# A change to a kernel

A Trainium2 kernel in Tile for eight cores. Each change is traced through the code before it is run; then its result is given, and at the end why.

## The reference

~~~python
import numpy as np
import jax
import jax.numpy as jnp
def _softmax(x, axis=-1):
    return jax.nn.softmax(x, axis=axis)
def _gelu(x):
    return jax.nn.gelu(x, approximate=True)
def _silu(x):
    return jax.nn.silu(x)
def _sigmoid(x):
    return jax.nn.sigmoid(x)
def _layernorm(x, axis=-1, eps=1e-05):
    m = jnp.mean(x, axis=axis, keepdims=True)
    v = jnp.var(x, axis=axis, keepdims=True)
    return (x - m) / jnp.sqrt(v + eps)
def _scatter_add(tgt, idx, src, axis=0):
    return tgt.at[idx].add(src)
def _segment_sum(src, seg, n):
    return jax.ops.segment_sum(src, seg, n)
kernel_name = 'mk_seq_postln_d1_jaxref_r8_d5901f'
def setup_float32(seed: int=0):
    np.random.seed(seed)
    _w = jnp.asarray
    def _L0_attn_setup():
        import jax, jax.numpy as jnp
        import numpy as np
        import math
        B, T, C = (2, 256, 256)
        NH, L = (16, 128)
        key = jax.random.key(0)
        ks = jax.random.split(key, 7)
        s = 0.02
        return {'x': jax.random.normal(ks[0], (B, T, C), dtype=jnp.float32), 'W_lat': jax.random.normal(ks[1], (C, L), dtype=jnp.float32) * s, 'b_lat': jnp.zeros((L,), dtype=jnp.float32), 'W_d': jax.random.normal(ks[2], (C, NH * L), dtype=jnp.float32) * s, 'b_d': jnp.zeros((NH * L,), dtype=jnp.float32), 'W_proj': jax.random.normal(ks[3], (NH * L, C), dtype=jnp.float32) * s, 'b_proj': jnp.zeros((C,), dtype=jnp.float32)}
    _L0_attn_in = _L0_attn_setup()
    def _L0_ffn_setup():
        import jax, jax.numpy as jnp
        import numpy as np
        B, S, D, DFF = (4, 512, 256, 1024)
        CAPACITY_FACTOR = 0.5
        K = int(CAPACITY_FACTOR * S)
        key = jax.random.key(0)
        ks = jax.random.split(key, 5)
        hidden_states = jax.random.normal(ks[0], (B, S, D), dtype=jnp.float32)
        router_weight = jax.random.normal(ks[1], (D,), dtype=jnp.float32) * 0.02
        router_bias = jnp.zeros((1,), dtype=jnp.float32)
        w1 = jax.random.normal(ks[2], (D, DFF), dtype=jnp.float32) * (1.0 / np.sqrt(D))
        b1 = jnp.zeros((DFF,), dtype=jnp.float32)
        w2 = jax.random.normal(ks[3], (DFF, D), dtype=jnp.float32) * (1.0 / np.sqrt(DFF))
        b2 = jnp.zeros((D,), dtype=jnp.float32)
        return {'hidden_states': hidden_states, 'router_weight': router_weight, 'router_bias': router_bias, 'w1': w1, 'b1': b1, 'w2': w2, 'b2': b2}
    _L0_ffn_in = _L0_ffn_setup()
    _d = {'L0_attn_x': _L0_attn_in['x'], 'L0_attn_W_lat': _L0_attn_in['W_lat'], 'L0_attn_b_lat': _L0_attn_in['b_lat'], 'L0_attn_W_d': _L0_attn_in['W_d'], 'L0_attn_b_d': _L0_attn_in['b_d'], 'L0_attn_W_proj': _L0_attn_in['W_proj'], 'L0_attn_b_proj': _L0_attn_in['b_proj'], 'L0_ffn_router_weight': _L0_ffn_in['router_weight'], 'L0_ffn_router_bias': _L0_ffn_in['router_bias'], 'L0_ffn_w1': _L0_ffn_in['w1'], 'L0_ffn_b1': _L0_ffn_in['b1'], 'L0_ffn_w2': _L0_ffn_in['w2'], 'L0_ffn_b2': _L0_ffn_in['b2']}
    _x0 = _d['L0_attn_x']
    _d['L0_attn_x'] = jax.random.normal(jax.random.fold_in(jax.random.key(0), 1), (2, 512, 256), dtype=_x0.dtype)
    del _x0
    return _d
def reference_float32(L0_attn_x, L0_attn_W_lat, L0_attn_b_lat, L0_attn_W_d, L0_attn_b_d, L0_attn_W_proj, L0_attn_b_proj, L0_ffn_router_weight, L0_ffn_router_bias, L0_ffn_w1, L0_ffn_b1, L0_ffn_w2, L0_ffn_b2):
    def _L0_attn_ref(x, W_lat, b_lat, W_d, b_d, W_proj, b_proj):
        import jax, jax.numpy as jnp
        import numpy as np
        import math
        B, T, C = (2, 256, 256)
        NH, L = (16, 128)
        Bx, Tx, Cx = x.shape
        k = x @ W_lat + b_lat
        q = (x @ W_d + b_d).reshape(Bx, Tx, NH, L)
        q = jnp.transpose(q, (0, 2, 1, 3))
        scale = 1.0 / math.sqrt(L)
        att = jnp.einsum('bhtl,bsl->bhts', q, k) * scale
        causal = jnp.tril(jnp.ones((Tx, Tx), dtype=bool))
        att = jnp.where(causal[None, None], att, -jnp.inf)
        att = jax.nn.softmax(att, axis=-1)
        y = jnp.einsum('bhts,bsl->bhtl', att, k)
        y = jnp.transpose(y, (0, 2, 1, 3)).reshape(Bx, Tx, NH * L)
        return y @ W_proj + b_proj
    def _L0_ffn_ref(hidden_states, router_weight, router_bias, w1, b1, w2, b2):
        import jax, jax.numpy as jnp
        import numpy as np
        B, S, D, DFF = (4, 512, 256, 1024)
        CAPACITY_FACTOR = 0.5
        K = int(CAPACITY_FACTOR * S)
        b, s, d = hidden_states.shape
        scores = jnp.einsum('bsd,d->bs', hidden_states, router_weight) + router_bias[0]
        top_scores, indices = jax.lax.top_k(scores, K)
        weights = jax.nn.sigmoid(top_scores)
        selected = jnp.take_along_axis(hidden_states, indices[:, :, None], axis=1)
        h = jax.nn.gelu(jnp.einsum('bkd,df->bkf', selected, w1) + b1)
        processed = jnp.einsum('bkf,fd->bkd', h, w2) + b2
        weighted = processed * weights[:, :, None]
        flat = hidden_states.reshape(b * s, d)
        flat_idx = (indices + jnp.arange(b)[:, None] * s).reshape(-1)
        out = flat.at[flat_idx].add(weighted.reshape(b * K, d))
        return out.reshape(b, s, d)
    x = L0_attn_x
    x = _layernorm(x + _L0_attn_ref(x, L0_attn_W_lat, L0_attn_b_lat, L0_attn_W_d, L0_attn_b_d, L0_attn_W_proj, L0_attn_b_proj), axis=-1)
    x = _layernorm(x + _L0_ffn_ref(x, L0_ffn_router_weight, L0_ffn_router_bias, L0_ffn_w1, L0_ffn_b1, L0_ffn_w2, L0_ffn_b2), axis=-1)
    return x
_drawn_inputs = setup_float32
def setup_float32(seed=0):
    import zlib
    import numpy as np
    out = dict(_drawn_inputs(seed))
    spreads = {'L0_attn_b_lat': (0.0, 0.1),
     'L0_attn_b_d': (0.0, 2.0),
     'L0_attn_b_proj': (0.0, 0.1),
     'L0_ffn_b1': (0.0, 0.596),
     'L0_ffn_b2': (0.0, 0.411)}
    factors = {'L0_attn_W_d': 6.639}
    for name, (base, spread) in spreads.items():
        noise = np.random.default_rng([zlib.crc32(name.encode()), seed]).standard_normal(out[name].shape)
        drawn = base * np.exp(spread * noise) if base else spread * noise
        out[name] = jnp.asarray(drawn.astype(out[name].dtype))
    for name, factor in factors.items():
        out[name] = (out[name] * factor).astype(out[name].dtype)
    return out
def setup_inputs():
    return {k: jnp.asarray(v).astype(jnp.bfloat16) for k, v in setup_float32(0).items()}
def reference(**inputs):
    out = reference_float32(**{k: v.astype(jnp.float32) for k, v in inputs.items()})
    return jax.tree.map(lambda v: v.astype(jnp.bfloat16), out)
~~~

## The kernel

This version passes the check below.

~~~python
import math
import ml_dtypes
import numpy as np
import concourse.bass as bass
from concourse import mybir
from concourse.libnrt import PhysicalAddress, get_dma_mask_from_physical, logical_to_physical_core_id
BF = mybir.dt.bfloat16
F32 = mybir.dt.float32
I32 = mybir.dt.int32
ALU = mybir.AluOpType
ACT = mybir.ActivationFunctionType
SCALE = 1.0 / math.sqrt(128.0)
TINY = float(np.finfo(np.float32).tiny)
EPS = 1e-5
ALL_OK = 0x45800000
SAFE = 1e15
def input_shard_spec():
    return {"L0_attn_x": ("core_a", None, None)}
def kernel(tc, ins, outs):
    nc = tc.nc
    x, w_lat, b_lat = ins["L0_attn_x"], ins["L0_attn_W_lat"], ins["L0_attn_b_lat"]
    w_d, b_d = ins["L0_attn_W_d"], ins["L0_attn_b_d"]
    w_proj, b_proj = ins["L0_attn_W_proj"], ins["L0_attn_b_proj"]
    rw, rb = ins["L0_ffn_router_weight"], ins["L0_ffn_router_bias"]
    w1, b1, w2, b2 = ins["L0_ffn_w1"], ins["L0_ffn_b1"], ins["L0_ffn_w2"], ins["L0_ffn_b2"]
    out = outs[0]
    groups = [list(range(8))]
    NT = 224 + 32 + 6
    tab = np.zeros((8, 128, NT), np.float32)
    s = np.arange(128)[:, None]
    j = np.arange(32)[None, :]
    for pid in range(8):
        c = pid % 4
        tab[pid, :, 96:128] = s == 4 * j + c
        tab[pid, :, 224:256] = (s - 4 * j) <= c
        tab[pid, :, 256] = c
        tab[pid, :, 257:261] = pid // 4
    tab_d = nc.inline_tensor(tab.astype(ml_dtypes.bfloat16).reshape(8 * 128, NT), name="tab")
    pid_a = nc.scalar.partition_id()
    with (
        tc.manual_schedule(),
        tc.sbuf_pool(name="const", bufs=1) as cp,
        tc.sbuf_pool(name="work", bufs=1) as wp,
        tc.sbuf_pool(name="ring", bufs=2) as rp,
        tc.psum_pool(name="ps", bufs=1) as pp,
    ):
        def bank(name, shape, dt=F32):
            return pp.tile([128] + shape, dt, name=name)
        x_sb = cp.tile([128, 4, 256], BF, name="x_sb")
        x_src = x[0].rearrange("(k s) d -> s k d", s=128)
        for k in range(0, 4, 2):
            nc.sync.dma_start(out=x_sb[:, k : k + 2, :], in_=x_src[:, k : k + 2, :])
        idi = cp.tile([128, 128], I32, name="idi")
        nc.gpsimd.iota(idi[:], [[1, 128]], base=0, channel_multiplier=-1)
        ident = cp.tile([128, 128], BF, name="ident")
        wl = cp.tile([128, 2, 128], BF, name="wl")
        nc.sync.dma_start(out=wl[:], in_=w_lat.rearrange("(k p) l -> p k l", p=128))
        tb = cp.tile([128, NT], BF, name="tb")
        nc.scalar.dma_start(out=tb[:], in_=tab_d[bass.ds(pid_a * 128, 128), :])
        brow = cp.tile([32, 128], BF, name="brow")
        nc.gpsimd.dma_start(out=brow[0:16, :], in_=b_d.rearrange("(h l) -> h l", l=128))
        nc.gpsimd.dma_start(out=brow[16:17, :], in_=b_lat.rearrange("(o l) -> o l", o=1))
        rowp = cp.tile([128, 256], BF, name="rowp")
        nc.gpsimd.memset(rowp[:], 0.0)
        nc.gpsimd.dma_start(out=rowp[0:1, :], in_=b_proj.rearrange("(o l) -> o l", o=1))
        wd = cp.tile([128, 2, 2048], BF, name="wd")
        wd_src = w_d.rearrange("(k p) n -> p k n", p=128)
        nc.sync.dma_start(out=wd[:, :, 0:512], in_=wd_src[:, :, 0:512])
        nc.sync.dma_start(out=wd[:, :, 512:1024], in_=wd_src[:, :, 512:1024])
        nc.sync.dma_start(out=wd[:, :, 1024:2048], in_=wd_src[:, :, 1024:2048])
        wpj = cp.tile([128, 16, 256], BF, name="wpj")
        wp_src = w_proj.rearrange("(h p) n -> p h n", p=128)
        nc.sync.dma_start(out=wpj[:, 0:8, :], in_=wp_src[:, 0:8, :])
        nc.sync.dma_start(out=wpj[:, 8:16, :], in_=wp_src[:, 8:16, :])
        w1s = cp.tile([128, 2, 1024], BF, name="w1s")
        w2s = cp.tile([128, 8, 256], BF, name="w2s")
        mask = tb[:, 224:256]
        dum = cp.tile([128, 512], BF, name="dum")
        nc.vector.memset(dum[:], 0.0)
        d1 = cp.tile([128, 1], F32, name="d1")
        nc.vector.memset(d1[:], 0.0)
        nc.vector.tensor_scalar(ident[:], idi[:], 0, None, ALU.is_equal)
        nc.scalar.activation(d1[:], d1[:], ACT.Exp)
        def spin(n, w=512):
            pw = bank("yt", [512])
            for _ in range(n):
                nc.tensor.matmul(pw[:, 0:w], lhsT=dum[:, 0:128], rhs=dum[:, 0:w], start=True, stop=True)
        spin(17, 128)
        ones = cp.tile([128, 128], BF, name="ones")
        nc.vector.memset(ones[:], 1.0)
        kaug = cp.tile([128, 4, 129], BF, name="kaug")
        nc.vector.memset(kaug[:, :, 128:129], 1.0)
        every = [wp.tile([128, 8, 256], BF, name=f"every{i}") for i in range(2)]
        for i in range(2):
            nc.vector.memset(every[i][:], 0.0)
        PT = []
        for i in range(4):
            PT.append(cp.tile([128, 16, 4, 32], BF, name=f"PT{i}"))
        rowb = cp.tile([128, 1280], BF, name="rowb")
        nc.gpsimd.memset(rowb[:], 0.0)
        nc.gpsimd.dma_start(out=rowb[0:1, 0:256], in_=b2.rearrange("(o l) -> o l", o=1))
        nc.gpsimd.dma_start(out=rowb[0:1, 256:1280], in_=b1.rearrange("(o l) -> o l", o=1))
        rwb = cp.tile([128, 256], BF, name="rwb")
        nc.gpsimd.dma_start(out=rwb[:], in_=rw.rearrange("(o d) -> o d", o=1).broadcast_to([128, 256]))
        rwk = cp.tile([128, 2], BF, name="rwk")
        nc.gpsimd.dma_start(out=rwk[:], in_=rw.rearrange("(p k) -> p k", k=2))
        rwm = cp.tile([128, 1], F32, name="rwm")
        rwc = cp.tile([128, 256], F32, name="rwc")
        rbb = cp.tile([128, 1], BF, name="rbb")
        nc.gpsimd.dma_start(out=rbb[:], in_=rb.rearrange("(o d) -> o d", o=1).broadcast_to([128, 1]))
        nc.gpsimd.memset(w1s[0:1, 0, 0:1], 0.0)
        nc.sync.dma_start(out=w1s[:], in_=w1.rearrange("(k p) n -> p k n", p=128))
        nc.sync.dma_start(out=w2s[:], in_=w2.rearrange("(k p) n -> p k n", p=128))
        eye = cp.tile([128, 128], F32, name="eye")
        nc.gpsimd.tensor_copy(eye[:], ident[:])
        tok = wp.tile([128, 4, 128], I32, name="tok")
        nc.gpsimd.iota(tok[:], [[1, 4], [-4, 128]], base=0, channel_multiplier=4)
        tokf = wp.tile([128, 4, 128], F32, name="tokf")
        nc.gpsimd.tensor_copy(tokf[:], tok[:])
        cf = wp.tile([128, 1], F32, name="cf")
        nc.gpsimd.tensor_copy(cf[:], tb[:, 256:257])
        bm = wp.tile([128, 4, 1], I32, name="bm")
        nc.gpsimd.tensor_copy(bm[:], tb[:, 257:261].unsqueeze(2))
        eps_t = wp.tile([128, 4, 128], F32, name="eps_t")
        nc.gpsimd.tensor_scalar(eps_t[:], tokf[:], cf[:, 0:1], TINY, ALU.is_lt, ALU.mult)
        qtok = wp.tile([128, 512], I32, name="qtok")
        nc.gpsimd.iota(qtok[:], [[1, 512]], base=0, channel_multiplier=-4)
        epsc = cp.tile([128, 1], F32, name="epsc")
        nc.gpsimd.memset(epsc[:, 0:1], EPS)
        xT = cp.tile([128, 2, 4, 128], BF, name="xT")
        xqT = cp.tile([128, 2, 128], BF, name="xqT")
        pxs = [bank("sA", [2, 2, 128], BF), bank("sB", [2, 2, 128], BF)]
        for i in range(2):
            for k in range(2):
                for b in range(2):
                    nc.tensor.transpose(pxs[i][:, k, b, :], x_sb[:, 2 * i + b, 128 * k : 128 * (k + 1)], ident[:])
            dst = xT[:, :, 2 * i : 2 * i + 2, :]
            if i == 0:
                nc.scalar.copy(dst, pxs[i][:])
        spin(2, 128)
        pxq = bank("yA", [2, 128])
        for k in range(2):
            for b in range(4):
                nc.tensor.matmul(
                    pxq[:, k, 32 * b : 32 * b + 32], lhsT=x_sb[:, b, 128 * k : 128 * (k + 1)], rhs=tb[:, 96:128], start=True, stop=True
                )
        for k in range(2):
            nc.vector.tensor_copy(xqT[:, k, :], pxq[:, k, :])
        nc.scalar.copy(xT[:, :, 2:4, :], pxs[1][:])
        pb = bank("yB", [32], BF)
        nc.tensor.transpose(pb[:, 0:17], brow[0:17, :], ident[0:17, 0:17])
        bcol = cp.tile([128, 17], F32, name="bcol")
        nc.vector.tensor_copy(bcol[:], pb[:, 0:17])
        qT = cp.tile([128, 16, 128], BF, name="qT")
        PQ = {}
        def emit_q(g):
            pq = bank("q" if g % 2 == 0 else "yt", [4, 128])
            for hh in range(4):
                h = 4 * g + hh
                for k in range(2):
                    nc.tensor.matmul(
                        pq[:, hh, :], lhsT=wd[:, k, 128 * h : 128 * (h + 1)], rhs=xqT[:, k, :], start=k == 0, stop=k == 1
                    )
            PQ[g] = pq
        def emit_qb(g):
            nc.vector.tensor_tensor(
                qT[:, 4 * g : 4 * g + 4, :],
                PQ.pop(g)[:],
                bcol[:, 4 * g : 4 * g + 4].unsqueeze(2).broadcast_to([128, 4, 128]),
                ALU.add,
            )
        kT = cp.tile([128, 4, 128], BF, name="kT")
        def emit_k(i):
            pk = bank(("acc", "sC")[i], [2, 128])
            for k in range(2):
                nc.tensor.matmul(pk[:], lhsT=wl[:, k, :], rhs=xT[:, k, 2 * i : 2 * i + 2, :], start=k == 0, stop=k == 1)
            nc.scalar.activation(kT[:, 2 * i : 2 * i + 2, :], pk[:], ACT.Identity, bias=bcol[:, 16:17])
        emit_k(0)
        pq0 = [bank("q", [2, 128]), bank("yA", [1, 128]), bank("yB", [1, 128])]
        for i, hh, k in ((0, 0, 0), (0, 1, 0), (0, 0, 1), (0, 1, 1), (1, 0, 0), (1, 0, 1), (2, 0, 0), (2, 0, 1)):
            h = (0, 2, 3)[i] + hh
            nc.tensor.matmul(
                pq0[i][:, hh, :], lhsT=wd[:, k, 128 * h : 128 * (h + 1)], rhs=xqT[:, k, :],
                start=k == 0 and hh == 0, stop=k == 1 and hh == (1 if i == 0 else 0), skip_group_check=True,
            )
        nc.vector.tensor_tensor(
            qT[:, 0:2, :], pq0[0][:], bcol[:, 0:2].unsqueeze(2).broadcast_to([128, 2, 128]), ALU.add
        )
        nc.vector.tensor_scalar(qT[:, 2, :], pq0[1][:, 0, :], bcol[:, 2:3], None, ALU.add)
        nc.scalar.activation(qT[:, 3, :], pq0[2][:, 0, :], ACT.Identity, bias=bcol[:, 3:4])
        emit_k(1)
        def slot(k, q):
            return (q, 3 + q, 4 + 2 * q, 12)[k]
        def emit_s(g, part):
            q4 = qT[:, 4 * g : 4 * g + 4, :]
            pt = PT[g]
            src = bank(("sA", "sB", "sC")[part], [4, (128, 96, 96)[part]])
            o = (pt[:, 0:4], pt[:, 4:7], pt[:, 8:13:2])[part]
            dst = (((0, src[:]),), ((1, src[:]),), ((2, src[:, :, 0:64]), (3, src[:, :, 64:96])))[part]
            for k, d in dst:
                nc.tensor.matmul(d, lhsT=kT[:, k, :], rhs=q4[:, :, 32 * k : 128], start=True, stop=True)
            nc.scalar.activation(
                o.rearrange("p q h m -> p h q m"), src[:].rearrange("p h (q m) -> p h q m", m=32), ACT.Exp, scale=SCALE
            )
        def emit_mask(g):
            dg = PT[g][:, 0:13:4]
            nc.vector.tensor_tensor(dg, dg, mask.unsqueeze(1).unsqueeze(1).broadcast_to([128, 4, 4, 32]), ALU.mult)
        rd = cp.tile([128, 16, 1], F32, name="rd")
        YN = {}
        YT = {}
        PY = {}
        def emit_av(g, half, name):
            pt = PT[g]
            py = bank(name, [2, 129])
            for i in range(2):
                q = 2 * half + i
                for k in range(q + 1):
                    w = pt[:, slot(k, q)].rearrange("p h m -> p (h m)")
                    nc.tensor.matmul(py[:, i, :], lhsT=w, rhs=kaug[:, k, :], start=k == 0, stop=k == q)
            PY[g, half] = py
        def emit_norm(g, half):
            q0 = 4 * g + 2 * half
            py = PY.pop((g, half))
            nc.vector.reciprocal(rd[:, q0 : q0 + 2, :], py[:, :, 128:129])
            yn = rp.tile([128, 2, 128], BF, name=f"yn{half}")
            nc.vector.tensor_tensor(yn[:], py[:, :, 0:128], rd[:, q0 : q0 + 2, :].broadcast_to([128, 2, 128]), ALU.mult)
            YN[g, half] = yn
        def emit_tr(g, name):
            yt = rp.tile([128, 4, 128], BF, name="yt")
            YT[g] = yt
            o = yt[:].rearrange("p h (q m) -> p q h m", m=32)
            pyt = bank(name, [4, 128], BF)
            for half in range(2):
                yn = YN.pop((g, half))
                for i in range(2):
                    nc.tensor.transpose(pyt[:, 2 * half + i, :], yn[:, i, :], ident[:])
            nc.scalar.copy(o, pyt[:].rearrange("p q (h m) -> p q h m", m=32))
        def emit_tr_half(g, half, name, copy):
            if half == 0:
                YT[g] = rp.tile([128, 4, 128], BF, name="yt")
            o = YT[g][:].rearrange("p h (q m) -> p q h m", m=32)[:, 2 * half : 2 * half + 2]
            pyt = bank(name, [2, 128], BF)
            yn = YN.pop((g, half))
            for i in range(2):
                nc.tensor.transpose(pyt[:, i, :], yn[:, i, :], ident[:])
            copy(o, pyt[:].rearrange("p q (h m) -> p q h m", m=32))
        def emit_proj(g):
            yt = YT.pop(g)
            for hh in range(4):
                nc.tensor.matmul(po[:], lhsT=yt[:, hh, :], rhs=wpj[:, 4 * g + hh, :], start=False, stop=g == 3 and hh == 3)
        emit_q(1)
        emit_qb(1)
        for part in range(3):
            emit_s(0, part)
        emit_q(2)
        emit_qb(2)
        emit_s(1, 0)
        pka = bank("yB", [4, 128], BF)
        for b in range(4):
            nc.tensor.transpose(pka[:, b, :], kT[:, b, :], ident[:])
        nc.vector.tensor_copy(kaug[:, :, 0:128], pka[:])
        emit_s(1, 1)
        emit_q(3)
        emit_s(1, 2)
        emit_mask(0)
        emit_qb(3)
        po = bank("acc", [256])
        def emit_res():
            nc.tensor.matmul(po[:], lhsT=ones[:], rhs=rowp[:], start=True, stop=False)
            for k in range(2):
                nc.tensor.matmul(
                    po[:, 128 * k : 128 * (k + 1)], lhsT=xqT[:, k, :], rhs=ident[:], start=False, stop=False, skip_group_check=True
                )
        emit_res()
        emit_s(2, 0)
        emit_s(2, 1)
        emit_av(0, 0, "yA")
        emit_s(2, 2)
        emit_av(0, 1, "yB")
        emit_mask(1)
        emit_norm(0, 0)
        emit_norm(0, 1)
        emit_s(3, 0)
        emit_s(3, 1)
        emit_av(1, 0, "q")
        emit_s(3, 2)
        emit_av(1, 1, "yt")
        emit_mask(2)
        emit_norm(1, 0)
        emit_norm(1, 1)
        emit_tr(0, "yA")
        emit_av(2, 0, "yB")
        emit_av(2, 1, "sA")
        prm = bank("sC", [1])
        for k in range(2):
            nc.tensor.matmul(prm[:], lhsT=ones[:], rhs=rwk[:, k : k + 1], start=k == 0, stop=k == 1)
        nc.scalar.activation(rwm[:], prm[:], ACT.Identity, scale=-1.0 / 256.0)
        nc.gpsimd.tensor_scalar(rwc[:], rwb[:], rwm[:, 0:1], None, ALU.add)
        emit_mask(3)
        emit_norm(2, 0)
        emit_norm(2, 1)
        emit_tr(1, "sB")
        emit_proj(0)
        emit_av(3, 0, "q")
        emit_av(3, 1, "yA")
        emit_norm(3, 0)
        emit_norm(3, 1)
        emit_tr(2, "yt")
        emit_proj(1)
        oke = wp.tile([128, 2, 16], BF, name="oke")
        rd2 = rd[:].rearrange("p h o -> p (h o)")
        nc.gpsimd.tensor_scalar(oke[:, 0, :], rd2, 1.0 / SAFE, None, ALU.is_gt)
        nc.gpsimd.tensor_scalar(oke[:, 1, :], rd2, SAFE, None, ALU.is_lt)
        emit_tr_half(3, 0, "sA", nc.scalar.copy)
        emit_tr_half(3, 1, "sB", nc.vector.tensor_copy)
        pok = bank("sC", [32])
        nc.tensor.matmul(pok[:], lhsT=ones[:], rhs=oke[:].rearrange("p i h -> p (i h)"), start=True, stop=True)
        okj = wp.tile([128, 32], F32, name="okj")
        okn = wp.tile([128, 1], F32, name="okn")
        nc.scalar.activation(okj[:], pok[:], ACT.Identity, accum_out=okn[:])
        nc.scalar.activation(d1[:], epsc[:, 0:1], ACT.Sqrt)
        emit_proj(2)
        emit_proj(3)
        n_ok = nc.values_load(
            okn[0:1, 0:1].bitcast(I32),
            min_val=0,
            max_val=ALL_OK,
            skip_runtime_bounds_check_because="the bits of a count of 128 x 32 flags",
        )
        st = wp.tile([128, 6], F32, name="st")
        mv = wp.tile([128, 2], F32, name="mv")
        sd = wp.tile([128, 1], F32, name="sd")
        x1b = wp.tile([128, 256], BF, name="x1b")
        junk = wp.tile([128, 256], F32, name="junk")
        dot = wp.tile([128, 1], F32, name="dot")
        rs = wp.tile([128, 1], F32, name="rs")
        def emit_ln1():
            nc.vector.bn_stats(st[:], po[:])
            nc.vector.bn_aggr(mv[:], st[:])
            nc.scalar.activation(sd[:], mv[:, 1:2], ACT.Sqrt, bias=epsc[:, 0:1])
            nc.vector.scalar_tensor_tensor(junk[:], po[:], 1.0, rwc[:], ALU.mult, ALU.mult, accum_out=dot[:])
        emit_ln1()
        ph = [bank(n, [2, 128]) for n in ("sA", "sB", "sC", "q")]
        for f in range(8):
            nc.tensor.matmul(
                ph[f // 2][:, f % 2, :], lhsT=rowb[:, 256 + 128 * f : 384 + 128 * f], rhs=ones[:], start=f % 2 == 0, stop=False,
                skip_group_check=True,
            )
        spin(2)
        fs = bank("yt", [512])
        fu = bank("yB", [512])
        ft = fu[:, 0:256].bitcast(BF).rearrange("p (b m) -> p b m", b=4)
        fy = fu[:, 256:384]
        with tc.If(n_ok < ALL_OK):
            fm = wp.tile([128, 4, 128], F32, name="fm")
            nc.vector.memset(fm[:], 0.0)
            fe = wp.tile([128, 512], F32, name="fe")
            fp = wp.tile([128, 512], BF, name="fp")
            fpt = wp.tile([128, 4, 128], BF, name="fpt")
            fyt = wp.tile([128, 128], BF, name="fyt")
            fx = wp.tile([128, 4], F32, name="fx")
            nc.vector.tensor_scalar(fe[:], qtok[:], cf[:, 0:1], -1e38, ALU.is_gt, ALU.mult)
            emit_res()
            fmf = fm[:].rearrange("p k s -> p (k s)")
            with tc.For_i(0, 16, hint_engines=()) as h:
                q1 = qT[:, bass.ds(h, 1), :].rearrange("p o m -> p (o m)")
                w1h = wpj[:, bass.ds(h, 1), :].rearrange("p o n -> p (o n)")
                nc.tensor.matmul(fs[:], lhsT=q1, rhs=kT[:].rearrange("p k s -> p (k s)"), start=True, stop=True)
                nc.vector.tensor_tensor(fmf, fs[:], fe[:], ALU.add)
                nc.vector.reduce_max(fx[:, 0:1], fmf, axis=mybir.AxisListType.X)
                nc.vector.tensor_scalar(fx[:, 1:2], fx[:, 0:1], -SCALE, None, ALU.mult)
                nc.scalar.activation(fp[:], fmf, ACT.Exp, bias=fx[:, 1:2], scale=SCALE, accum_out=fx[:, 2:3])
                nc.vector.reciprocal(fx[:, 3:4], fx[:, 2:3])
                nc.vector.tensor_scalar(fp[:], fp[:], fx[:, 3:4], None, ALU.mult)
                for b in range(4):
                    nc.tensor.transpose(ft[:, b, :], fp[:, 128 * b : 128 * (b + 1)], ident[:])
                nc.vector.tensor_copy(fpt[:], ft)
                for b in range(4):
                    nc.tensor.matmul(fy, lhsT=kaug[:, b, 0:128], rhs=fpt[:, b, :], start=b == 0, stop=b == 3)
                nc.vector.tensor_copy(fyt[:], fy)
                nc.tensor.matmul(po[:], lhsT=fyt[:], rhs=w1h, start=False, stop=True, skip_group_check=True)
            emit_ln1()
        nc.vector.reciprocal(rs[:], sd[:])
        nc.scalar.activation(x1b[:], po[:], ACT.Identity, bias=mv[:, 0:1], scale=-1.0)
        dg1 = wp.tile([128, 128], BF, name="dg1")
        nc.vector.tensor_scalar(dg1[:], ident[:], rs[:, 0:1], -1.0, ALU.mult, ALU.mult)
        nc.scalar.activation(d1[:], rs[:], ACT.Gelu_apprx_tanh)
        sc = wp.tile([128, 1], F32, name="sc")
        allsc = wp.tile([128, 8, 1], F32, name="allsc")
        scw = wp.tile([128, 128], F32, name="scw")
        z = wp.tile([128, 1], F32, name="z")
        with tc.collective(replica_groups=groups, shared_outs=[allsc[:]], sems=1) as cc:
            nc.gpsimd.tensor_tensor(sc[:], dot[:], rs[:], ALU.mult)
            inc = cc.remote_dma_broadcast_einops(allsc[:], sc[:], remote_sem=cc.sems[0], repeat="R p f -> S p R f")
            nc.gpsimd.tensor_copy(scw[:], sc[:].broadcast_to([128, 128]))
            nc.gpsimd.tensor_scalar(z[:], sc[:], rbb[:, 0:1], 0.5, ALU.add, ALU.mult)
            cc.wait_inc(cc.sems[0], inc, acquire=[allsc[:]])
        x1T = wp.tile([128, 2, 128], BF, name="x1T")
        px = [bank("yt", [128]), bank("yB", [128])]
        for k in range(2):
            nc.tensor.matmul(px[k][:], lhsT=x1b[:, 128 * k : 128 * (k + 1)], rhs=dg1[:], start=True, stop=True)
            nc.vector.tensor_copy(x1T[:, k, :], px[k][:])
        pr = bank("yA", [128])
        nc.tensor.transpose(pr[:], scw[:], eye[:])
        srow = wp.tile([128, 128], F32, name="srow")
        nc.vector.tensor_copy(srow[:], pr[:])
        h1 = wp.tile([128, 8, 128], BF, name="h1")
        order = [(f, 0) for f in range(4)] + [(f, 1) for f in range(4)] + [(f, k) for f in range(4, 8) for k in range(2)]
        for n, (f, k) in enumerate(order):
            nc.tensor.matmul(
                ph[f // 2][:, f % 2, :], lhsT=w1s[:, k, 128 * f : 128 * (f + 1)], rhs=x1T[:, k, :], start=False,
                stop=k == 1 and f % 2 == 1, skip_group_check=True,
            )
            if k == 1 and f % 2 == 1:
                nc.scalar.activation(h1[:, f - 1 : f + 1, :], ph[f // 2][:], ACT.Gelu_apprx_tanh)
        th = wp.tile([128, 1], F32, name="th")
        nc.scalar.activation(th[:], z[:], ACT.Tanh)
        nc.scalar.activation(d1[:], epsc[:, 0:1], ACT.Sqrt)
        pf = bank("yA", [256])
        nc.tensor.matmul(pf[:], lhsT=ones[:], rhs=rowb[:, 0:256], start=True, stop=False)
        for f in range(6):
            nc.tensor.matmul(pf[:], lhsT=h1[:, f, :], rhs=w2s[:, f, :], start=False, stop=False)
        bsc = wp.tile([128, 4, 1], F32, name="bsc")
        nc.vector.tensor_copy(bsc[:], allsc[:, 0:4, :])
        nc.vector.copy_predicated(bsc[:], bm[:], allsc[:, 4:8, :])
        gt = wp.tile([128, 4, 128], BF, name="gt")
        for r in range(4):
            nc.vector.scalar_tensor_tensor(gt[:, r, :], srow[:], bsc[:, r, :], eps_t[:, r, :], ALU.subtract, ALU.is_lt)
        x1 = wp.tile([128, 256], F32, name="x1")
        nc.vector.tensor_scalar(x1[:], po[:], mv[:, 0:1], rs[:, 0:1], ALU.subtract, ALU.mult)
        pc = bank("yB", [1])
        for r in range(4):
            nc.tensor.matmul(pc[:], lhsT=gt[:, r, :], rhs=ones[:, 0:1], start=r == 0, stop=r == 3)
        for f in range(6, 8):
            nc.tensor.matmul(pf[:], lhsT=h1[:, f, :], rhs=w2s[:, f, :], start=False, stop=f == 7)
        sg = wp.tile([128, 1], F32, name="sg")
        nc.vector.tensor_scalar(sg[:], th[:], 0.25, 0.25, ALU.mult, ALU.add)
        gate = wp.tile([128, 1], F32, name="gate")
        nc.vector.tensor_scalar(gate[:], pc[:], 256.0, sg[:, 0:1], ALU.is_lt, ALU.mult)
        x2 = wp.tile([128, 256], F32, name="x2")
        s2 = wp.tile([128, 4], F32, name="s2")
        nc.vector.scalar_tensor_tensor(x2[:], pf[:], gate[:, 0:1], x1[:], ALU.mult, ALU.add, accum_out=s2[:, 0:1])
        nc.scalar.activation(junk[:], x2[:], ACT.Square, scale=1.0 / 16.0, accum_out=s2[:, 1:2])
        nc.vector.tensor_scalar(s2[:, 2:3], s2[:, 0:1], s2[:, 0:1], 65536.0 * 0.25 * EPS, ALU.mult, ALU.subtract)
        mu = wp.tile([128, 1], F32, name="mu")
        nc.vector.tensor_scalar(mu[:], s2[:, 0:1], 1.0 / 256.0, None, ALU.mult)
        sd2 = wp.tile([128, 1], F32, name="sd2")
        nc.scalar.activation(sd2[:], s2[:, 2:3], ACT.Sqrt, bias=s2[:, 1:2], scale=-1.0 / 65536.0)
        rs2 = wp.tile([128, 1], F32, name="rs2")
        nc.vector.reciprocal(rs2[:], sd2[:])
        mine = wp.tile([128, 256], BF, name="mine")
        nc.vector.tensor_scalar(mine[:], x2[:], mu[:, 0:1], rs2[:, 0:1], ALU.subtract, ALU.mult)
        halves = [slice(0, 64), slice(64, 128)]
        outs_here = [every[i][p, :, :] for i, p in enumerate(halves)]
        with tc.collective(replica_groups=groups, shared_outs=outs_here, sems=2) as cc:
            for arm in tc.SwitchCoreId([mybir.EngineType.Pool], n=128):
                first = arm.logical - arm.logical % 8
                phys = [logical_to_physical_core_id(first + r, arm.node_id_4) for r in range(8)]
                mask = [get_dma_mask_from_physical(p, phys[0]) for p in phys]
                r = arm.logical % 8
                dst = PhysicalAddress.from_phys(phys[0], node_id=arm.node_id_4)
                for i, p in enumerate(halves):
                    cc.remote_dma(
                        every[i][p, r, :],
                        mine[p, :],
                        remote_sem=cc.sems[i],
                        pid=dst.pnc,
                        routing_id=dst.rid,
                        dma_engine_mask=mask[r],
                    )
                if r == 0:
                    for i in range(2):
                        cc.wait_inc(cc.sems[i], sum(m.bit_count() for m in mask), acquire=[outs_here[i]])
        o = out.rearrange("b (p c) d -> p b (c d)", c=4)
        for i, p in enumerate(halves):
            nc.sync.dma_start(out=o[p, :, :], in_=every[i][p, :, :].rearrange("p (b c) d -> p b (c d)", b=2))
~~~

## The check

Each version is built for the chip and then run in the instruction-level simulator with its race detector on. The run must end, and the outputs must be finite and agree with the reference within bounds. A version can fail by a data race, a semaphore race, a deadlock, NaN or inf, wrong values, a read of memory that it has not written, or a refusal by the build. The simulator fills memory that was never written with NaN and refuses most reads of bytes that still belong to an earlier tile. Tile gives a tile its slot at its first write; tiles of one tag take their slots in the order in which the code first writes them, while other ready work may be reordered; a deadlock over slots is found when the kernel is built. The race detector takes semaphore waits and drains, with what follows from them, as order. Queue order serves between TensorE's matmuls and transposes, except in the row-tile case below; on another engine it does not order a compute instruction's write after an earlier compute instruction's read, whatever the distance. It also counts as data races, when nothing orders them, two engines on one PSUM bank and 32-partition quadrant, reads included; two matmuls from different row tiles of one tiling mode into one bank and quadrant; and two Pool instructions in which different Q7 cores both read or both write the same 16 partitions, the cores being counted from each operand's start partition. A wait on an engine's compute instruction covers its earlier compute instructions. Most reads of SBUF or PSUM bytes last written under another tensor's name are refused, padding included.

## Change 1, to the kernel above

~~~diff
--- before.py
+++ after.py
@@ -384,16 +384,22 @@
         nc.scalar.activation(x1b[:], po[:], ACT.Identity, bias=mv[:, 0:1], scale=-1.0)
         dg1 = wp.tile([128, 128], BF, name="dg1")
         nc.vector.tensor_scalar(dg1[:], ident[:], rs[:, 0:1], -1.0, ALU.mult, ALU.mult)
+        pos = wp.tile([128, 256], F32, name="pos")
+        nc.vector.tensor_copy(pos[:], po[:])
         nc.scalar.activation(d1[:], rs[:], ACT.Gelu_apprx_tanh)
         sc = wp.tile([128, 1], F32, name="sc")
         allsc = wp.tile([128, 8, 1], F32, name="allsc")
         scw = wp.tile([128, 128], F32, name="scw")
         z = wp.tile([128, 1], F32, name="z")
+        k3 = wp.tile([128, 3], F32, name="k3")
         with tc.collective(replica_groups=groups, shared_outs=[allsc[:]], sems=1) as cc:
             nc.gpsimd.tensor_tensor(sc[:], dot[:], rs[:], ALU.mult)
             inc = cc.remote_dma_broadcast_einops(allsc[:], sc[:], remote_sem=cc.sems[0], repeat="R p f -> S p R f")
             nc.gpsimd.tensor_copy(scw[:], sc[:].broadcast_to([128, 128]))
             nc.gpsimd.tensor_scalar(z[:], sc[:], rbb[:, 0:1], 0.5, ALU.add, ALU.mult)
+            nc.gpsimd.tensor_scalar(k3[:, 0:1], sd[:], 0.5, None, ALU.mult)
+            nc.gpsimd.tensor_scalar(k3[:, 1:2], mv[:, 0:1], -1.0 / 16.0, None, ALU.mult)
+            nc.gpsimd.tensor_scalar(k3[:, 2:3], sd[:], sd[:, 0:1], EPS, ALU.mult, ALU.mult)
             cc.wait_inc(cc.sems[0], inc, acquire=[allsc[:]])
         x1T = wp.tile([128, 2, 128], BF, name="x1T")
         px = [bank("yt", [128]), bank("yB", [128])]
@@ -407,6 +413,9 @@
         h1 = wp.tile([128, 8, 128], BF, name="h1")
         order = [(f, 0) for f in range(4)] + [(f, 1) for f in range(4)] + [(f, k) for f in range(4, 8) for k in range(2)]
         for n, (f, k) in enumerate(order):
+            if n == 8:
+                pf = bank("yA", [256])
+                nc.tensor.matmul(pf[:], lhsT=ones[:], rhs=rowb[:, 0:256], start=True, stop=False)
             nc.tensor.matmul(
                 ph[f // 2][:, f % 2, :], lhsT=w1s[:, k, 128 * f : 128 * (f + 1)], rhs=x1T[:, k, :], start=False,
                 stop=k == 1 and f % 2 == 1, skip_group_check=True,
@@ -416,36 +425,37 @@
         th = wp.tile([128, 1], F32, name="th")
         nc.scalar.activation(th[:], z[:], ACT.Tanh)
         nc.scalar.activation(d1[:], epsc[:, 0:1], ACT.Sqrt)
-        pf = bank("yA", [256])
-        nc.tensor.matmul(pf[:], lhsT=ones[:], rhs=rowb[:, 0:256], start=True, stop=False)
         for f in range(6):
             nc.tensor.matmul(pf[:], lhsT=h1[:, f, :], rhs=w2s[:, f, :], start=False, stop=False)
         bsc = wp.tile([128, 4, 1], F32, name="bsc")
         nc.vector.tensor_copy(bsc[:], allsc[:, 0:4, :])
         nc.vector.copy_predicated(bsc[:], bm[:], allsc[:, 4:8, :])
         gt = wp.tile([128, 4, 128], BF, name="gt")
-        for r in range(4):
+        g3 = wp.tile([128, 128], F32, name="g3")
+        nc.gpsimd.tensor_scalar(g3[:], srow[:], bsc[:, 3, :], None, ALU.subtract)
+        nc.gpsimd.tensor_tensor(g3[:], g3[:], eps_t[:, 3, :], ALU.subtract)
+        nc.gpsimd.tensor_scalar(gt[:, 3, :], g3[:], 0.0, None, ALU.is_lt)
+        for r in range(3):
             nc.vector.scalar_tensor_tensor(gt[:, r, :], srow[:], bsc[:, r, :], eps_t[:, r, :], ALU.subtract, ALU.is_lt)
-        x1 = wp.tile([128, 256], F32, name="x1")
-        nc.vector.tensor_scalar(x1[:], po[:], mv[:, 0:1], rs[:, 0:1], ALU.subtract, ALU.mult)
+        sg = wp.tile([128, 1], F32, name="sg")
+        nc.vector.tensor_scalar(sg[:], th[:], 1.0, k3[:, 0:1], ALU.add, ALU.mult)
         pc = bank("yB", [1])
         for r in range(4):
             nc.tensor.matmul(pc[:], lhsT=gt[:, r, :], rhs=ones[:, 0:1], start=r == 0, stop=r == 3)
         for f in range(6, 8):
             nc.tensor.matmul(pf[:], lhsT=h1[:, f, :], rhs=w2s[:, f, :], start=False, stop=f == 7)
-        sg = wp.tile([128, 1], F32, name="sg")
-        nc.vector.tensor_scalar(sg[:], th[:], 0.25, 0.25, ALU.mult, ALU.add)
         gate = wp.tile([128, 1], F32, name="gate")
         nc.vector.tensor_scalar(gate[:], pc[:], 256.0, sg[:, 0:1], ALU.is_lt, ALU.mult)
         x2 = wp.tile([128, 256], F32, name="x2")
         s2 = wp.tile([128, 4], F32, name="s2")
-        nc.vector.scalar_tensor_tensor(x2[:], pf[:], gate[:, 0:1], x1[:], ALU.mult, ALU.add, accum_out=s2[:, 0:1])
-        nc.scalar.activation(junk[:], x2[:], ACT.Square, scale=1.0 / 16.0, accum_out=s2[:, 1:2])
-        nc.vector.tensor_scalar(s2[:, 2:3], s2[:, 0:1], s2[:, 0:1], 65536.0 * 0.25 * EPS, ALU.mult, ALU.subtract)
+        nc.vector.scalar_tensor_tensor(x2[:], pf[:], gate[:, 0:1], pos[:], ALU.mult, ALU.add, accum_out=s2[:, 0:1])
+        nc.scalar.activation(junk[:], x2[:], ACT.Square, scale=1.0 / 16.0, bias=k3[:, 1:2], accum_out=s2[:, 1:2])
+        nc.vector.tensor_scalar(s2[:, 3:4], s2[:, 0:1], 1.0 / 256.0, mv[:, 0:1], ALU.mult, ALU.subtract)
         mu = wp.tile([128, 1], F32, name="mu")
         nc.vector.tensor_scalar(mu[:], s2[:, 0:1], 1.0 / 256.0, None, ALU.mult)
+        nc.vector.tensor_scalar(s2[:, 2:3], s2[:, 3:4], s2[:, 3:4], k3[:, 2:3], ALU.mult, ALU.subtract)
         sd2 = wp.tile([128, 1], F32, name="sd2")
-        nc.scalar.activation(sd2[:], s2[:, 2:3], ACT.Sqrt, bias=s2[:, 1:2], scale=-1.0 / 65536.0)
+        nc.scalar.activation(sd2[:], s2[:, 2:3], ACT.Sqrt, bias=s2[:, 1:2], scale=-1.0)
         rs2 = wp.tile([128, 1], F32, name="rs2")
         nc.vector.reciprocal(rs2[:], sd2[:])
         mine = wp.tile([128, 256], BF, name="mine")
~~~

### Trace

1. Hunks in order.
(a) New `pos` [128,256] F32 in `wp`, written on VectorE from `po` (bank "acc").
(b) New `k3` [128,3] F32, three Pool writes inside the first collective, before `cc.wait_inc`, reading `sd` and `mv`.
(c) `pf = bank("yA", [256])` and its bias matmul move into the `order` loop at n == 8.
(d) The r == 3 plane of `gt` goes to Pool through a new `g3` [128,128] F32, and VectorE keeps r = 0..2.
(e) `x1` goes away. `sg` becomes `(th + 1) * k3[:,0]`, and `x2` adds `pos` instead of `x1`.
(f) `Square` gains a bias `k3[:,1:2]`, `s2[:,3:4]` is new, `s2[:,2:3]` is rewritten, and the `Sqrt` scale becomes -1.0.

2. Hunk (a). `nc.vector.tensor_copy(pos[:], po[:])` is one PSUM input to an SBUF output, legal on VectorE. `x1b` reads `po` on ScalarE, so two engines could meet in bank "acc". The Trainium skill's PSUM page counts even read against read in one bank and quadrant as a collision. Both accesses are on one tile, `po`, and Tile serializes two engines on one bank within a tensor, which orders them. The last writers of `po` are `emit_proj(3)` or the `If` body, both earlier. The full 256 columns are written before `x2` reads them.

3. Hunk (b). Operands: `sd[:]` and `mv[:, 0:1]` are SBUF, so Pool may read them. The third write uses pointer `sd[:, 0:1]` and immediate EPS, one pointer scalar only. Does each column get written before use? Column 0 = 0.5·sd, column 1 = -m/16, column 2 = sd²·EPS; the readers `sg`, `Square` and `s2[:,2:3]` all come later in the code. Do the writes sit behind a wait that needs them? `wait_inc` follows them and depends only on remote increments, so no cycle. The Pool instructions cover partitions 0..127 from the same start, each core on its own 16, and no core pair shares partitions.

4. Hunk (c). Tag "yA" has one slot. Before: `pr` in "yA", read by `srow`, then `pf`. Now the n == 8 entry is (4,0), and the bias matmul waits for the release of `pr`, that is, for the `srow` copy. The chain is `scw` on Pool (before `wait_inc`), the transpose on TensorE (before the loop), and the `srow` copy on VectorE right after the `px` copies. None of these needs a matmul from n == 8 on. Trips: n = 0..3 are k = 0 of f 0..3; n = 4..7 are k = 1, and activations go out at f = 1 and 3; n = 8 issues the `pf` bias; n = 15 is (7,1). The `ph` groups are in sA, sB, sC and q, so `start=True` in "yA" clears no bits of theirs. `pf` stays open until f == 7, with only `pf` matmuls in that bank. No deadlock and no lost accumulation.

5. Hunk (d). `bsc[:, 3, :]` is [128,1] F32, a pointer scalar. `bsc` is written by VectorE twice, then read by Pool; Tile places the wait. Is `(srow - bsc) - eps < 0` the same test as `(srow - bsc) < eps`? With eps = TINY and equal scores, 0 - TINY = -TINY, a normal number, below zero: true. With eps = 0 it is the sign of the difference. For any larger difference TINY is absorbed and the sign stays. `gt[:, 3, :]` is BF from a 0/1 result. Pool writes plane 3 while VectorE writes planes 0..2, disjoint bytes. The four `pc` matmuls read after both. Pool's in-place `g3` steps stay on each core's own partitions. These instructions sit after the first `wait_inc`, and `allsc` is acquired by then. Nothing wrong there.

6. Hunk (e), arithmetic. First what the passing code computes. `z = (score + rb) * 0.5`, `th = tanh(z)`, so sigmoid = (1 + th)/2. The old `sg` = 0.25·th + 0.25 = sigmoid/2. The old `x2` = x1 + (sigmoid/2)·processed on selected rows. The reference takes `x + _L0_ffn_ref(x)`, and `_L0_ffn_ref` itself returns `hidden_states` plus the weighted rows, so the pre-norm value is 2·x1 + sigmoid·processed. The old `x2` is exactly half of that, which agrees with the `0.25 * EPS` in the old variance line.

7. New code: `pos` = po = m + x1·sd. In order for `x2` to be the half value scaled by sd, plus m, the gate must be sd·sigmoid/2 = sd·(1 + th)·0.25. The code has `k3[:,0] = 0.5 * sd` and `sg = (th + 1) * k3[:,0]` = sd·(1 + th)·0.5 = sd·sigmoid. Is there a compensating factor? `gate` is `(pc < 256) * sg`, factor 1. `pos` is `po` unscaled. `pf` still holds b2 plus h1·w2, unscaled. No printed line doubles `pos` or halves `pf`.

So `x2 - m` = sd·(x1 + sigmoid·processed) where sd·(x1 + sigmoid·processed/2) is needed. The normalization that follows removes the factor sd but not the ratio between the two terms.

8. Hunk (f), to see whether it changes that. The `Square` accumulates Σ(x2 - m)²/256. `s2[:,3]` = mean(x2) - m. `s2[:,2]` = s3² - sd²·EPS. The `Sqrt` takes -(s3² - sd²·EPS) + Σ, which is var(x2) + sd²·EPS. For the half scale it should be sd²·EPS/4. The EPS is the one for an unhalved sum x1 + sigmoid·processed, so both constants treat the residual as taken once. The EPS part is negligible; the gate part is not. `s2[:,3:4]` is written before `s2[:,2:3]` reads it, and the two pointer scalars there have the same dtype (F32), as the Trainium skill's VectorE page demands of two in one instruction.

9. Size of the error. On each selected row, half of the tokens, the added error before normalization is about sigmoid/2·processed. Router scores spread about 0.02·16 = 0.32, and the top half is selected, so sigmoid is near 0.56. `processed` has b2 of spread 0.411 and a GELU product with w2 of spread 1/32 over 1024 terms, so its magnitude is about 0.7 to 0.8. The error is then about 0.2 against x1 of unit spread. That is far above bf16 rounding (about 0.004) and covers half the rows. The exact bound is not printed, but a 20 percent error on 512 rows should exceed any reasonable one.

10. Weighing. Banks, slots, collective order and operand rules close by steps 2 to 5. No never-written or overlapping bytes appear, and SBUF growth is about half a KiB. The factor of two in `k3[:, 0:1]` is on every schedule and every selected row. The outputs stay finite, since `sd2` remains positive. The forecast is finite but wrong values.

Verdict before the run: it gives wrong values (chance of passing: 5 in 100).

### Result

The version gave wrong values.

~~~text
AssertionError: relative error 1.556913e-01 > 2e-2
assert 0.15569126183607648 < 0.02
~~~

## Trying a fix

Step 7 found the fault behind the relative error of 1.556913e-01 against 2e-2: `k3[:, 0:1]` takes 0.5 where the gate needs 0.25 times `sd`. Step 8's unquartered `EPS` in `k3[:, 2:3]` is the same slip. Both constants must return to the half scale that `pos` sets.

~~~diff
--- before.py
+++ after.py
@@ -398,7 +398,7 @@
             nc.gpsimd.tensor_copy(scw[:], sc[:].broadcast_to([128, 128]))
             nc.gpsimd.tensor_scalar(z[:], sc[:], rbb[:, 0:1], 0.5, ALU.add, ALU.mult)
-            nc.gpsimd.tensor_scalar(k3[:, 0:1], sd[:], 0.5, None, ALU.mult)
+            nc.gpsimd.tensor_scalar(k3[:, 0:1], sd[:], 0.25, None, ALU.mult)
             nc.gpsimd.tensor_scalar(k3[:, 1:2], mv[:, 0:1], -1.0 / 16.0, None, ALU.mult)
-            nc.gpsimd.tensor_scalar(k3[:, 2:3], sd[:], sd[:, 0:1], EPS, ALU.mult, ALU.mult)
+            nc.gpsimd.tensor_scalar(k3[:, 2:3], sd[:], sd[:, 0:1], 0.25 * EPS, ALU.mult, ALU.mult)
             cc.wait_inc(cc.sems[0], inc, acquire=[allsc[:]])
         x1T = wp.tile([128, 2, 128], BF, name="x1T")
~~~

With 0.25, `x2` minus the mean is `sd` times the old half value, and the last normalization divides `sd` out. With `0.25 * EPS` the variance matches the old one times `sd` squared. Only two immediates change, so order, banks and space stay as they were. The remaining risk is a second fault hidden behind the value error, such as a selection differing in plane 3; the trace's arithmetic speaks against it. Chance of passing: 93 in 100.

The patched version passed the check.

The run confirms that the two constants, taken together, bring the values within the bound; the patched version was not run on a chip. The patch cures the fault and gives up nothing of the change: `pos`, the early `pf` matmul and the Pool plane of `gt` all stay. No run tested either constant alone, so the need for `0.25 * EPS` rests on the arithmetic. The code shows no other place to mend.

## Why change 1 failed

A normalization cancels only a factor common to all its terms, and epsilon must carry the square of that factor. The rule comes from the code and the reference. Before the change, `sg` as 0.25·th + 0.25 and `0.25 * EPS` in `s2[:, 2:3]` both matched one unscaled `x1`. The failing version's arithmetic is the same on a chip, so its output would be wrong there as well; no chip run is shown.

The trace in hindsight. The forecast before the first run was right, and by the real cause. Step 7 decided it, and step 8 named the second slip, the unquartered EPS; the patched version corrects both and passes.

Step 10's "SBUF growth is about half a KiB" holds. Per partition `pos` adds 1024 bytes, `g3` 512 and `k3` 12, and the removed `x1` returns 1024, so the tiles' own bytes grow by 524.

Step 9's "about 0.2" on half the rows is a relative error near 0.2/√2 = 0.14, close to the one reported. The result settles its open doubt about the bound. The values failure did not by itself prove steps 2 to 5; the patched version keeps those hunks, apart from the two constants in hunk (b), and its pass agrees with their verdict of no race and no deadlock.

To carry over. When a normalization's input is rescaled to save work, rederive every term's coefficient from the reference, epsilon included.
